# A change to a kernel

A Trainium2 kernel in raw Bass. Each change is traced through the code before it is run; then its result is given, and at the end why.

## The inputs

From the reference program:

~~~python
kernel_name = 'mk_gnn_resnorm_d2_gnn_r32_9633d2'
~~~

The reference program's inputs, by name, type and shape:

~~~text
x: float32 [3125, 16]
src: int32 [100000]
dst: int32 [100000]
L0_gnn_W1: float32 [64, 32]
L0_gnn_b1: float32 [64]
L0_gnn_W2: float32 [16, 64]
L0_gnn_b2: float32 [16]
L1_gnn_W1: float32 [16, 32]
L1_gnn_b1: float32 [32]
L1_gnn_gamma: float32 [32]
L1_gnn_beta: float32 [32]
L1_gnn_W2: float32 [32, 16]
L1_gnn_b2: float32 [16]
~~~

## The kernel

This version passes the check below. Parts that the changes do not touch are left out, as marked.

~~~python
import concourse.bass as bass
from concourse import mybir
from contextlib import ExitStack
F32 = mybir.dt.float32
BF16 = mybir.dt.bfloat16
F16 = mybir.dt.float16
I32 = mybir.dt.int32
ALU = mybir.AluOpType
ACT = mybir.ActivationFunctionType
AX = mybir.AxisListType
SP = mybir.EngineType.SP
DVE = mybir.EngineType.DVE
P = 128
N_NODES = 3125
N_EDGES = 100000
D = 16
HID0 = 64
HID1 = 32
LO = 8
NB = -(-(N_NODES + 1) // LO)
NT = -(-NB // P)
TAIL = NB - (NT - 1) * P
PAD = N_NODES
QLO = 64
NQ = -(-(NB * LO) // QLO)
G = 4
NCH = -(-N_EDGES // (P * G)) * G
NG = NCH // G
RT = -(-NCH // P)
HG = 16
LN_EPS = 1e-5
WG = 32
WH = 16
NH = 2 * NG
LANES = 128
NHI = -(-NB * LO // LANES)
NKEY = NHI * WH
NA = NB * LO + WH
NBLK = 7
BLK = -(-NB * LO // NBLK)
WROW = 2 * HID0 + D
SPLIT = 3
PIECES = 8
KSRC = 6 * D
KDST = SPLIT * WG
YS = PIECES * D // 2
FROW = YS + D
NPAIR = NG // 2
SLOTS = 4
TURNS = NPAIR // SLOTS
GP = 2
FRING = 16
MAX_COUNT = 256
KR = (N_NODES - (NT - 1) * P * LO) // LO
def gnn(nc, x, src, dst, w0_in, b0_in, w0_out, b0_out, w1, b1, gamma, beta, w2, b2, consts, out):
    with ExitStack() as ctx:
        def sb(name, shape, dt=F32):
            return ctx.enter_context(nc.sbuf_tensor(name, shape, dt))
        def sem(name):
            return ctx.enter_context(nc.semaphore(name))
# ... lines 61 to 78 left out
        h_base = sb("h_base", [P, NH], I32)
# ... lines 80 to 82 left out
        zeros = sb("zeros", [P, P])
# ... lines 84 to 104 left out
        t_n = sb("t_n", [P, NT * LO, D])
        st = sb("st", [P, 4, NT * LO])
        al = sb("al", [P, NB])
        h_al = sb("h_al", [P, 2, NB])
        hc_al = sb("hc_al", [P, 2, NB])
        bn = sb("bn", [P, 8])
        stage = ExitStack()
        def esb(name, shape, dt=F32):
            return stage.enter_context(nc.sbuf_tensor(name, shape, dt))
        lo_stage = esb("lo_stage", [P, 16])
        oh_lo = esb("oh_lo", [P, 8, 2, LANES], BF16)
        oh_key = esb("oh_key", [P, 4, 2, NKEY], BF16)
        cnt_stage = esb("cnt_stage", [P, 4, NKEY], BF16)
        stage.close()
        y_hl = esb("y_hl", [P, NHI, D])
        r_hl = esb("r_hl", [P, NHI, D])
        y3 = esb("y3", [P, NHI, 3, D], BF16)
        agg3 = esb("agg3", [3 * D, NBLK * BLK])
        ctx.enter_context(stage.pop_all())
        room = ExitStack()
        stage = room
        node_i = esb("node_i", [P, 2, NCH], I32)
        a_f = esb("a_f", [P, 2, NCH])
        b_f = esb("b_f", [P, 2, NCH])
        dst_rel = esb("dst_rel", [P, NCH])
        f_win = esb("f_win", [P, 2 * SLOTS, WROW], BF16)
        stage = ExitStack()
# ... lines 132 to 159 left out
        prod = esb("prod", [P, G * 2, D])
# ... lines 161 to 164 left out
        dots = esb("dots", [P, G * 2])
        oh_a = esb("oh_a", [P, 2, G * 2, LO])
        m8 = esb("m8", [P, 2, G * 2, LO, D])
        RING = 4
        oh_b = esb("oh_b", [P, RING, NB])
        stage.close()
        f_rows = esb("f_rows", [P, SLOTS, 2 * G, FROW + D])
        f_stage = esb("f_stage", [P, SLOTS, 2 * G], I32)
        f_xT = esb("f_xT", [P, 2, G * P], BF16)
        f_ohT = esb("f_ohT", [P, 2 * SLOTS, G * P], BF16)
        f_dst = esb("f_dst", [P, 2 * SLOTS, G * P], BF16)
        f_hid = esb("f_hid", [P, 2, G * P])
        f_sq = esb("f_sq", [P, 2, 4 * G, D])
# ... lines 178 to 182 left out
        f_dots = esb("f_dots", [P, 4 * G])
        f_oha = esb("f_oha", [P, 2 * G, LO])
        f_m8 = esb("f_m8", [P, 2, 2 * G, LO, D])
        f_ohd = esb("f_ohd", [P, 2, 2 * G, WG])
        f_ohb = esb("f_ohb", [P, FRING, NB])
        acc_dst = esb("acc_dst", [D, NB * LO + WG])
        stage.close()
        room.close()
        counts = sb("counts", [P, NHI, NA], BF16)
        counts_f = counts[:, :, :].rearrange("p h n -> p (h n)").bitcast(F32)
        NZ = NHI * NA // 2
        ZP = NZ // 3
        hist_d = nc.dram_tensor("hist_d", (2, NQ * QLO), F32, kind="Internal").ap()
        table = [nc.dram_tensor(f"table{k}", (NB * LO, w), F32, kind="Internal").ap()
                 for k, w in enumerate((2 * D, D, D))]
        f_table = nc.dram_tensor("f_table", (NB * LO, FROW), F32, kind="Internal").ap()
        w_rows = nc.dram_tensor("w_rows", (SPLIT, NB * LO + WG, WROW), BF16, kind="Internal").ap()
        dst_d = nc.dram_tensor("dst_d", (NCH * P,), BF16, kind="Internal").ap()
        g_base_d = nc.dram_tensor("g_base_d", (NG,), I32, kind="Internal").ap()
        h_base_d = nc.dram_tensor("h_base_d", (NH,), I32, kind="Internal").ap()
        banks = [ctx.enter_context(nc.psum_tensor(f"bank{i}", [P, 512], F32)) for i in range(8)]
# ... lines 204 to 222 left out
        dve_fast = sem("dve_fast")
# ... lines 224 to 256 left out
        acc_ready = [sem(f"acc_ready{k}") for k in range(4)]
        al_ready = [sem(f"al_ready{k}") for k in range(5)]
        nl_ready = [sem(f"nl_ready{k}") for k in range(4)]
        root_in = [sem(f"root_in{k}") for k in range(3)]
        root_out = [sem(f"root_out{k}") for k in range(3)]
# ... lines 262 to 304 left out
        zeroed = sem("zeroed")
# ... lines 306 to 308 left out
        c_ps = sem("c_ps")
        dst_added = sem("dst_added")
        c_sb = sem("c_sb")
        c_added = sem("c_added")
# ... lines 313 to 317 left out
        PROJ_OUT = 16 * (2 * SPLIT + 1)
# ... lines 319 to 321 left out
            def load(dst_ap, src_ap, which=None):
                which = which or loaded
                n_loads[which] = n_loads.get(which, 0) + 16
                nc.sync.dma_start(dst_ap, src_ap).then_inc(which, 16)
# ... lines 326 to 391 left out
            def store_table(k, tile):
                sync.wait_ge(tab_ready[k], 1 if k else 2)
                nc.sync.dma_start(table[k][0:m, :].rearrange("(t b a) f -> b t (a f)", b=P, a=LO),
                                  tile[:, 0:NT - 1, :]).then_inc(tab_out[k], 16)
                nc.sync.dma_start(table[k][m:NB * LO, :].rearrange("(b a) f -> b (a f)", a=LO),
                                  tile[0:TAIL, NT - 1, :]).then_inc(tab_out[k], 16)
# ... lines 398 to 414 left out
                def windows(i, slots):
                    n = 2 * len(slots)
                    _, bases = nc.values_load_multi_w_load_instructions(
                        g_base[0:1, bass.ds(i * (2 * SLOTS) + GP, n)], engines=(SP,), min_val=0, max_val=NB * LO - 1)
                    for q in range(n):
                        sync.wait_ge(f_front, i * (2 * SLOTS) + q + 1)
                        sync.nop(nofuse=True)
                        nc.sync.dma_start(f_win[0:KDST, q, :], w_rows[:, bass.ds(bases[q], WG), :]).then_inc(f_in[q], 16)
                        nc.sync.dma_start(f_dst[0:KDST, q, :],
                                          dst_d[bass.ds(i * (2 * SLOTS * G * P) + q * G * P, G * P)].unsqueeze(0)
                                          .to_broadcast([KDST, G * P])).then_inc(f_in[q], 16)
# ... lines 426 to 446 left out
        def _(pool):
# ... lines 448 to 452 left out
            for t in range(NT):
                w = min(P, NB - t * P)
                k = slice(t * LO, (t + 1) * LO)
                nc.gpsimd.tensor_tensor(w_proj_f[0:w, k, :], w_proj_f[0:w, k, :], part_t[0:w, 0, k, :], ALU.subtract).then_inc(pool_step, 1)
                pool.wait_ge(pool_step, 3 * t + 1)
                nc.gpsimd.tensor_copy(part_t[0:w, 1, k, :], w_proj_f[0:w, k, :]).then_inc(pool_step, 1)
                pool.wait_ge(pool_step, 3 * t + 2)
                nc.gpsimd.tensor_tensor(part_t[0:w, 2, k, :], w_proj_f[0:w, k, :], part_t[0:w, 1, k, :], ALU.subtract).then_inc(pool_step, 1)
            pool.wait_ge(pool_step, 3 * NT)
            nc.gpsimd.memset(no_rows[:, :], 0.0).then_inc(parts_ready, 1)
            pool.wait_ge(parts, 1)
            pool.wait_ge(f_tab_out, 32)
# ... lines 465 to 467 left out
            with pool.If(fast > 0):
                for _ in range(SLOTS):
                    pool.sem_inc(f_free, 1)
                def gather(i, m):
                    j = i * SLOTS + m
                    pool.wait_ge(f_free, j + 1)
                    nc.gpsimd.tensor_copy(f_stage[:, m, :], node_i[:, 0, bass.ds(j * (2 * G), 2 * G)]).then_inc(f_staged, 1)
                    pool.wait_ge(f_staged, j + 1)
                    pool.nop(nofuse=True)
                    for c in range(2 * G):
                        nc.gpsimd.indirect_dma_start(
                            out=f_rows[:, m, c, 0:FROW], out_offset=None, in_=f_table,
                            in_offset=bass.IndirectOffsetOnAxis(ap=f_stage[:, m, c:c + 1], axis=0)
                        ).then_inc(f_gath[m], 16)
                with pool.Fori(0, TURNS) as i:
                    for m in range(SLOTS):
                        gather(i, m)
                for m in range(NPAIR - TURNS * SLOTS):
                    gather(TURNS, m)
                pool.wait_ge(acc_ready[3], 1)
                pool.wait_ge(dst_added, 1)
                nc.gpsimd.memset(counts_f[:, 0:ZP], 0.0).then_inc(zeroed, 1)
                for _ in range(8):
                    pool.sem_inc(c_lo, 1)
                with pool.Fori(0, NH // 8) as i:
                    pool.wait_ge(c_lo, i * 8 + 8)
                    pool.nop(nofuse=True)
                    nc.gpsimd.tensor_copy(lo_stage[:, :], lo_f[:, bass.ds(i * 16, 16)]).then_inc(c_los, 1)
                    pool.wait_ge(c_los, i + 1)
                    pool.nop(nofuse=True)
                    for r in range(8):
                        pool.wait_ge(c_ps, i * 8 + r + 1)
                        pool.nop(nofuse=True)
                        nc.gpsimd.tensor_scalar(oh_lo[:, r, 0, :], iota_k[:, 0:LANES], lo_stage[:, 2 * r:2 * r + 1], None,
                                                ALU.is_equal).then_inc(c_lo, 1)
            with pool.Else():
                for u in range(2):
                    pool.sem_inc(g_free_dve, 1)
                with pool.Fori(0, NG // 2) as i:
                    for u in range(2):
                        pool.wait_ge(turned, 2 * i + u + 1)
                        nc.gpsimd.tensor_copy(idx_stage[:, u, :, :],
                                              node_i[:, :, bass.ds(i * (2 * G) + u * G, G)]).then_inc(staged, 1)
                        pool.wait_ge(staged, 2 * i + u + 1)
                        pool.nop(nofuse=True)
# ... lines 513 to 520 left out
                for k in range(2):
# ... lines 522 to 524 left out
                    with pool.Fori(0, NG // 2) as i:
                        for u in range(2):
                            pool.wait_ge(l_free[k], 2 * i + u + 1)
                            nc.gpsimd.tensor_copy(idx_stage[:, u, 0, :],
                                                  node_i[:, 0, bass.ds(i * (2 * G) + u * G, G)]).then_inc(l_staged[k], 1)
                            pool.wait_ge(l_staged[k], 2 * i + u + 1)
                            pool.nop(nofuse=True)
# ... lines 532 to 537 left out
        def _(act):
            def front(n, u):
                act.wait_ge(turned, 2 * n + u + 1)
                nc.scalar.activation(xT[:, u, :], p_tr[u][0:64, :], ACT.Copy).then_inc(x_ready, 1)
                act.wait_ge(pre_ready, 2 * n + u - 1)
                nc.scalar.activation(hidT[:, u, :], p_hid[u][:, :], ACT.Relu,
                                     bias=bias_hid[:, 0:1]).then_inc(hid_ready, 1)
            act.wait_ge(xa_ps, 1)
            nc.scalar.activation(xa[:, :], misc[:, 0:NB], ACT.Copy).then_inc(xa_sb, 1)
            for t in range(NT):
                w = min(P, NB - t * P)
                for h in range(2):
                    k = t * LO + 4 * h
                    act.wait_ge(proj_ps, 2 * t + h + 1)
                    ps = p_tr[h][0:w, :].rearrange("p (a n) -> p a n", a=4)
                    nc.scalar.activation(w_table[0:w, 0, k:k + 4, 0:2 * HID0], ps, ACT.Copy)
                    nc.scalar.activation(w_proj_f[0:w, k:k + 4, :], ps, ACT.Copy).then_inc(win_w, 1)
            act.wait_ge(deg_ready, 1)
            nc.scalar.activation(dinv[:, :, :], dinv[:, :, :], ACT.Sqrt).then_inc(deg_root, 1)
            act.wait_ge(loaded, n_loads[loaded])
            act.wait_ge(flag_ready, 1)
            act.wait_ge(proj_out, PROJ_OUT)
            act.wait_ge(f_tab_out, 32)
            act.wait_ge(tab_out[0], 32)
            fast = act.value_load(flag[0:1, 0:1], min_val=0, max_val=1)
            def rows_out(i, m):
                j = i * SLOTS + m
                for gg in range(2):
                    act.wait_ge(f_turned, j * 2 + gg + 1)
                    turned_b = p_tr[gg][:, 0:G * P // 2].bitcast(BF16)
                    nc.scalar.activation(f_xT[0:KSRC, gg, :], turned_b[0:KSRC, :], ACT.Copy)
                    nc.scalar.activation(f_ohT[KSRC:P, 2 * (m % SLOTS) + gg, :], turned_b[KSRC:P, :], ACT.Copy).then_inc(f_xready, 1)
            def fast_front(i, m, ahead=True):
                j, w = i * SLOTS + m, m % 2
                for gg in range(2):
                    act.wait_ge(f_pre, j * 2 + gg + 1)
                    nc.scalar.activation(f_hid[:, gg, :], p_hid[gg][:, :], ACT.Relu,
                                         bias=bias_hid[:, 0:1]).then_inc(f_relu, 1)
                if ahead:
                    rows_out(i, m + 1)
                act.wait_ge(f_ref, j + 1)
                nc.scalar.activation(f_rows[:, m, :, FROW:FROW + D],
                                     p_ref[w][:, 4 * G * D:6 * G * D].rearrange("p (c f) -> p c f", f=D), ACT.Copy).then_inc(f_sqr, 1)
                act.wait_ge(f_sqd, j + 1)
                nc.scalar.activation(f_sq[:, w, :, :], p_ref[w][:, 0:4 * G * D].rearrange("p (c f) -> p c f", f=D),
                                     ACT.Square).then_inc(f_sqr, 1)
            with act.If(fast > 0):
                rows_out(0, 0)
                with act.Fori(0, TURNS) as i:
                    for m in range(SLOTS):
                        fast_front(i, m)
                for m in range(NPAIR - TURNS * SLOTS):
                    fast_front(TURNS, m, TURNS * SLOTS + m + 1 < NPAIR)
                def counts_out(i):
                    for r in range(8):
                        act.wait_ge(c_ps, i * 8 + r + 9)
                        act.nop(nofuse=True)
                        act.wait_ge(c_added, i * 8 + r + 1)
                        nc.scalar.activation(cnt_stage[:, r % 4, :], banks[r][:, 0:NKEY], ACT.Copy).then_inc(c_sb, 1)
                with act.Fori(0, NH // 8) as i:
                    counts_out(i)
            with act.Else():
                with act.Fori(0, NG // 2) as i:
                    front(i + 1, 0)
                    front(i + 1, 1)
            def root(k):
                act.wait_ge(root_in[k], 1)
                nc.scalar.activation(st[:, 2, :], st[:, 2, :], ACT.Sqrt).then_inc(root_out[k], 1)
            def product(k):
                with act.If(fast > 0):
                    for blk in range(1, NBLK, 2):
                        act.wait_ge(sp_ps[k], blk + 1)
                        nc.scalar.activation(agg3[:, blk * BLK:(blk + 1) * BLK], banks[blk][0:3 * D, 0:BLK],
                                             ACT.Copy).then_inc(sp_act[k], 1)
            root(0)
            product(0)
            act.wait_ge(root_in[1], 1)
            nc.scalar.activation(bn[:, 3:4], bn[:, 3:4], ACT.Sqrt).then_inc(root_out[1], 1)
            act.wait_ge(bn_ready, 1)
            for h in range(2):
                nc.scalar.activation(h_al[:, h, :], hc_al[:, h, :], ACT.Relu, scale=bn[:, 5:6],
# ... lines 619 to 622 left out
        def _(vec):
            counted = {dve: 0, dve_fast: 0, dve_general: 0}
            def step(ins, at=None, on=dve):
                counted[on] += 1
                ins.then_inc(on, 1)
                vec.wait_ge(on, counted[on] if at is None else at[0] * at[1] + counted[on])
            def tick(ins, on):
                counted[on] += 1
                ins.then_inc(on, 1)
            def settle(on, at=None):
                vec.wait_ge(on, counted[on] if at is None else at[0] * at[1] + counted[on])
            V = nc.vector
            def cover(tiles):
                for tile, value in tiles:
                    ins = V.memset(tile[tuple(slice(None) for _ in tile.shape)], value)
                return ins
# ... lines 639 to 671 left out
            def part_of_node(mask, shift, to):
                if shift is None:
                    step(V.tensor_scalar(part_i[:, :, :], node_i[:, :, :], mask, None, ALU.bitwise_and))
                else:
                    step(V.tensor_scalar(part_i[:, :, :], node_i[:, :, :], shift, None, ALU.logical_shift_right))
                step(V.tensor_copy(to[:, :, :], part_i[:, :, :]))
# ... lines 678 to 759 left out
            def bcast(t):
                return t.unsqueeze(2).to_broadcast([P, G * 2, D])
# ... lines 762 to 796 left out
            def one_hots(n, r0, sides, chunk, ready, used):
                for c in range(G):
                    for s in sides:
                        r = r0 % RING
                        vec.wait_ge(used, n + r0)
                        V.tensor_scalar(oh_b[:, r, :], iota_b, b_f[:, s, bass.ds(chunk + c, 1)], None,
                                        ALU.is_equal).then_inc(ready, 1)
                        r0 += 1
                return r0
            def fb(t):
                return t.unsqueeze(2).to_broadcast([P, 4 * G, D])
            def dst_one_hots(i, m, gg):
                q, turn = 2 * (m % SLOTS) + gg, i + m // SLOTS
                vec.wait_ge(f_in[q], turn * 32 + 32)
                V.tensor_scalar(f_ohT[0:KDST, q, :], f_dst[0:KDST, q, :], lane32[0:KDST, :], None, ALU.is_equal).then_inc(f_ohdt, 1)
            def add_window(j, w, gg, base):
                vec.wait_ge(f_wadd, j * 2 + gg + 1)
                k = 2 * (1 - w) + gg
                V.tensor_tensor(acc_dst[:, bass.ds(base, WG)], acc_dst[:, bass.ds(base, WG)],
                                misc[0:D, k * WG:(k + 1) * WG], ALU.add).then_inc(f_wadd, 1)
            def src_one_hot(j, m, c):
                vec.wait_ge(f_ohu, j * (2 * G) + c + 1)
                V.tensor_scalar(f_ohb[:, (m * 2 * G + c) % FRING, :], iota_b, b_f[:, 0, bass.ds(j * (2 * G) + c, 1)], None,
                                ALU.is_equal).then_inc(f_oh, 1)
# ... lines 821 to 878 left out
            def add_bases(i, n):
                _, bases = nc.values_load_multi_w_load_instructions(
                    g_base[0:1, bass.ds(i * (2 * SLOTS), n)], engines=(DVE,), min_val=0, max_val=NB * LO - 1)
                return bases
            def half_one_hots(i, r):
                h = i * 8 + r
                vec.wait_ge(c_ps, h + 5)
                for c in range(2):
                    V.tensor_scalar(oh_key[:, r % 4, c, :], iota_h[:, :], key_f[:, bass.ds(h * 2 + c, 1)], None,
                                    ALU.is_equal)
                V.tensor_scalar(oh_lo[:, r % 8, 1, :], iota_h[:, 0:LANES], lo_f[:, bass.ds(h * 2 + 1, 1)], None,
                                ALU.is_equal).then_inc(c_key, 1)
            def half_add(i, r, base):
                h = i * 8 + r
                vec.wait_ge(c_sb, h + 9)
                vec.wait_ge(c_added, h + 4)
                V.tensor_tensor(counts[:, :, bass.ds(base, WH)], counts[:, :, bass.ds(base, WH)],
                                cnt_stage[:, r % 4, :].rearrange("p (h d) -> p h d", d=WH), ALU.add).then_inc(c_added, 1)
            def half_bases(i):
                _, bases = nc.values_load_multi_w_load_instructions(
                    h_base[0:1, bass.ds(i * 8, 8)], engines=(DVE,), min_val=0, max_val=NB * LO - 1)
                return bases
            def nodes_from(bank, on):
                w = (NT - 1) * LO
                V.tensor_copy(s_n[:, 0:w, :], bank[:, 0:w * D].rearrange("p (c f) -> p c f", f=D))
                step(V.tensor_copy(s_n[0:TAIL, w:w + LO, :],
                                   bank[0:TAIL, w * D:(w + LO) * D].rearrange("p (c f) -> p c f", f=D)), on=on)
            def to_nodes(k):
                vec.wait_ge(acc_ready[k], 1)
                V.tensor_copy(al[:, :], acc[:, 0:NB]).then_inc(al_ready[k], 1)
                vec.wait_ge(nl_ready[k], 1)
                nodes_from(misc, dve_general)
            FSP = 9
            SPG = 13
            with vec.If(fast > 0):
                step(V.memset(acc_dst[:, :], 0.0), on=dve_fast)
                for _ in range(2):
                    vec.sem_inc(f_done, 1)
                    vec.sem_inc(f_sqd, 1)
                vec.sem_inc(f_wadd, 1)
                for m in range(2):
                    for gg in range(2):
                        dst_one_hots(0, m, gg)
                before = counted[dve_fast]
                with vec.Fori(0, TURNS) as i:
                    bases = add_bases(i, 2 * SLOTS)
                    for m in range(SLOTS):
                        fast_pair(i, m, True, bases[2 * m:2 * m + 2], (i, SLOTS * FSP))
                assert counted[dve_fast] == before + SLOTS * FSP, counted[dve_fast] - before
                counted[dve_fast] = before + TURNS * SLOTS * FSP
# ... lines 929 to 933 left out
                for gg in range(2):
                    add_window(NPAIR, NPAIR % 2, gg, bases[2 * rest + gg])
                vec.wait_ge(acc_ready[3], 1)
                V.tensor_copy(al[:, :], acc[:, 0:NB]).then_inc(al_ready[0], 1)
                vec.wait_ge(nl_ready[0], 1)
                nodes_from(misc, dve_fast)
                vec.wait_ge(dst_nl, 1)
                w = (NT - 1) * LO
                V.tensor_tensor(s_n[:, 0:w, :], s_n[:, 0:w, :], p_ref[0][:, 0:w * D].rearrange("p (c f) -> p c f", f=D), ALU.add)
                V.tensor_tensor(s_n[0:TAIL, w:w + LO, :], s_n[0:TAIL, w:w + LO, :],
                                p_ref[0][0:TAIL, w * D:(w + LO) * D].rearrange("p (c f) -> p c f", f=D),
                                ALU.add).then_inc(dst_added, 1)
                vec.wait_ge(dst_added, 1)
                V.memset(counts_f[:, ZP:NZ], 0.0)
                vec.wait_ge(zeroed, 1)
                for _ in range(4):
                    vec.sem_inc(c_added, 1)
                half_one_hots(0, 0)
                half_one_hots(0, 1)
                with vec.Fori(0, NH // 8 - 1) as i:
                    bases = half_bases(i)
                    for r in range(8):
                        half_one_hots(i, r + 2)
                        half_add(i, r, bases[r])
                i = NH // 8 - 1
                bases = half_bases(i)
                for r in range(8):
                    if r < 6:
                        half_one_hots(i, r + 2)
                    half_add(i, r, bases[r])
                step(V.memset(y_hl[:, :, :], 0.0), on=dve_fast)
            with vec.Else():
                step(V.tensor_copy(bias_rep[:, :, :].rearrange("p (g s) f -> p g (s f)", s=2),
                                   bias_ref[:, :, :].rearrange("p s f -> p (s f)").unsqueeze(1).to_broadcast([P, 2 * G, 2 * D])), on=dve_general)
                before = counted[dve_general]
                with vec.Fori(0, NG // 2) as i:
                    for u in range(2):
# ... lines 971 to 976 left out
            def nbc(t):
                return t.unsqueeze(2).to_broadcast([P, NT * LO, D])
            def layer_norm(k, to, last=None):
                step(V.tensor_reduce(st[:, 0, :], s_n[:, :, :], AX.X, ALU.add))
                step(V.tensor_scalar(st[:, 1, :], st[:, 0, :], 1.0 / D, None, ALU.mult))
                step(V.tensor_tensor(s_n[:, :, :], s_n[:, :, :], nbc(st[:, 1, :]), ALU.subtract))
                step(V.tensor_tensor(t_n[:, :, :], s_n[:, :, :], s_n[:, :, :], ALU.mult))
                step(V.tensor_reduce(st[:, 0, :], t_n[:, :, :], AX.X, ALU.add))
                V.tensor_scalar(st[:, 2, :], st[:, 0, :], 1.0 / D, LN_EPS, ALU.mult, ALU.add).then_inc(root_in[k], 1)
                vec.wait_ge(root_out[k], 1)
                step(V.reciprocal(st[:, 3, :], st[:, 2, :]))
                ins = V.tensor_tensor(to[:, :, :], s_n[:, :, :], nbc(st[:, 3, :]), ALU.mult)
                if last is None:
                    step(ins)
                else:
                    ins.then_inc(last, 1)
            step(V.tensor_tensor(s_n[:, :, :], s_n[:, :, :], d0, ALU.mult))
            step(V.tensor_tensor(s_n[:, :, :], s_n[:, :, :], x_n[:, :, :], ALU.add))
            step(V.scalar_tensor_tensor(s_n[:, :, :].rearrange("p c f -> p (c f)"),
                                        s_n[:, :, :].rearrange("p c f -> p (c f)"), 0.0,
                                        x_n[:, :, :].rearrange("p c f -> p (c f)"), ALU.max, ALU.add))
            layer_norm(0, x1_n)
            V.tensor_tensor(y_n[:, :, :], x1_n[:, :, :], d1, ALU.mult).then_inc(tab_ready[1], 1)
            vec.wait_ge(tab_ready[1], 1)
            def aggregate(k):
                with vec.Fori(0, NG // 2) as i:
                    for u in range(2):
                        chunk = i * (2 * G) + u * G
                        V.tensor_tensor(oh_a[:, u, 0:G, :], a_f[:, 1, bass.ds(chunk, G)].unsqueeze(2).to_broadcast([P, G, LO]),
                                        iota_b[:, 0:LO].unsqueeze(1).to_broadcast([P, G, LO]), ALU.is_equal).then_inc(l_oha[k], 1)
                        vec.wait_ge(l_oha[k], i * 2 + u + 1)
                        vec.wait_ge(l_gathered[k][u], i * (16 * G) + 16 * G)
                        V.tensor_tensor(m8[:, u, 0:G, :, :], oh_a[:, u, 0:G, :].unsqueeze(3).to_broadcast([P, G, LO, D]),
                                        g_xy[:, u, :, 0, 0:D].unsqueeze(2).to_broadcast([P, G, LO, D]),
                                        ALU.mult).then_inc(l_ready[k], 1)
                        vec.wait_ge(l_ready[k], 2 * i + u + 1)
                        V.tensor_copy(st[0:1, 0, 0:1], st[0:1, 1, 0:1]).then_inc(l_free[k], 1)
                        one_hots(i * (2 * G) + 1, u * G, (1,), chunk, l_oh[k], l_ohu[k])
            def product(k):
                vec.wait_ge(hl_in[k], 32)
                step(V.tensor_copy(y3[:, :, 0, :], y_hl[:, :, :]), on=dve_fast)
                step(V.tensor_tensor(r_hl[:, :, :], y_hl[:, :, :], y3[:, :, 0, :], ALU.subtract), on=dve_fast)
                step(V.tensor_copy(y3[:, :, 1, :], r_hl[:, :, :]), on=dve_fast)
                V.tensor_tensor(y3[:, :, 2, :], r_hl[:, :, :], y3[:, :, 1, :], ALU.subtract).then_inc(y3_ready[k], 1)
                for blk in range(0, NBLK, 2):
                    vec.wait_ge(sp_ps[k], blk + 1)
                    V.tensor_copy(agg3[:, blk * BLK:(blk + 1) * BLK], banks[blk][0:3 * D, 0:BLK]).then_inc(sp_sb[k], 1)
                vec.wait_ge(nl_ready[k + 1], 1)
                nodes_from(misc, dve_fast)
            def sum_over_edges(k):
                with vec.If(fast > 0):
                    product(k)
                with vec.Else():
                    aggregate(k)
                    to_nodes(k + 1)
# ... lines 1032 to 1040 left out
            def zero_padding(t):
                for a in range(N_NODES - (NB - 1) * LO, LO):
                    r = (a - 4) * HID1
                    ins = V.memset(t[r:r + HID1, 1, NB - 1:NB], 0.0)
                step(ins)
# ... lines 1046 to 1076 left out
        def _(pe):
            M = nc.tensor.matmul
# ... lines 1079 to 1114 left out
            def turn(i, m):
                slot, time = m % SLOTS, i + m // SLOTS
                pe.wait_ge(f_gath[slot], time * (16 * 2 * G) + 16 * 2 * G)
                pe.nop(nofuse=True)
                for gg in range(2):
                    out_b = p_tr[gg][:, 0:G * P // 2].bitcast(BF16)
                    for c in range(G):
                        ins = nc.tensor.transpose(out_b[:, c * P:(c + 1) * P],
                                                  f_rows[:, slot, gg * G + c, 0:YS].bitcast(BF16), ident_b[:, :])
                    ins.then_inc(f_turned, 1)
            def fast_front(i, m, ahead=True):
                j, w, slot = i * SLOTS + m, m % 2, m % SLOTS
                for gg in range(2):
                    q = 2 * slot + gg
                    pe.wait_ge(f_ohdt, j * 2 + gg + 1)
                    pe.wait_ge(f_xready, j * 2 + gg + 1)
                    M(p_hid[gg][:, :], w_all[0:KSRC, :], f_xT[0:KSRC, gg, :], start=True, stop=False)
                    M(p_hid[gg][:, :], f_win[:, q, 0:2 * HID0], f_ohT[:, q, :], start=False, stop=True).then_inc(f_pre, 1)
                pe.wait_ge(f_done, j + 1)
                for gg in range(2):
                    q = 2 * slot + gg
                    for c in range(G):
                        k = 4 * G * D + (gg * G + c) * D
                        ins = M(p_ref[w][:, k:k + D], f_ohT[:, q, c * P:(c + 1) * P], f_win[:, q, 2 * HID0:WROW],
                                start=True, stop=True)
                    ins.then_inc(f_front, 1)
                if ahead:
                    turn(i, m + 1)
            def reflections(j, w, c):
                if c == 0:
                    M(p_ref[w][:, 0:4 * G * D], ones3[:, :], bias3[:, :], start=True, stop=False, skip_group_check=True)
                if c % G == 0:
                    pe.wait_ge(f_relu, j * 2 + c // G + 1)
                ins = M(p_ref[w][:, c * 2 * D:(c + 1) * 2 * D], f_hid[:, c // G, (c % G) * P:(c % G + 1) * P], w_ref[:, :],
                        start=False, stop=(c == 2 * G - 1), skip_group_check=True)
                if c == 2 * G - 1:
                    ins.then_inc(f_ref, 1)
            def scatter_windows(j, w):
                pe.wait_ge(f_mready, j + 1)
                for gg in range(2):
                    k = 2 * w + gg
                    for c in range(gg * G, gg * G + G):
                        ins = M(misc[0:D, k * WG:(k + 1) * WG], f_msg[:, w, 2 * c + 1, :], f_ohd[:, w, c, :],
                                start=(c % G == 0), stop=(c % G == G - 1))
                ins.then_inc(f_winps, 1)
            def scatter_chunk(j, m, c):
                pe.wait_ge(f_oh, j * (2 * G) + c + 1)
                M(acc[:, 0:NB], f_m8[:, m % 2, c, :, :].rearrange("p a f -> p (a f)"), f_ohb[:, (m * 2 * G + c) % FRING, :],
                  start=False, stop=False, skip_group_check=True).then_inc(f_ohu, 1)
            def count_half(i, r):
                h = i * 8 + r
                pe.wait_ge(c_sb, h + 1)
                pe.wait_ge(c_lo, h + 9)
                pe.wait_ge(c_key, h + 1)
                for c in range(2):
                    ins = M(banks[r][:, 0:NKEY], oh_lo[:, r, c, :], oh_key[:, r % 4, c, :], start=(c == 0), stop=(c == 1))
                ins.then_inc(c_ps, 1)
            def front(n, u):
                pe.wait_ge(gathered[u], n * (16 * 2 * G))
                pe.nop(nofuse=True)
                for c in range(G):
                    ins = nc.tensor.transpose(p_tr[u][0:64, c * P:(c + 1) * P],
                                              g_xy[:, u, c, :, :].rearrange("p s f -> p (s f)"), ident)
                ins.then_inc(turned, 1)
                pe.wait_ge(x_ready, 2 * n + u - 1)
                M(p_hid[u][:, :], w_hid[:, :], xT[:, u, :], start=True, stop=True).then_inc(pre_ready, 1)
                pe.wait_ge(v_taken, 2 * n + u - 1)
                pe.wait_ge(hid_ready, 2 * n + u - 1)
                for c in range(G):
                    ins = M(p_ref[u][:, c * 2 * D:(c + 1) * 2 * D], hidT[:, u, c * P:(c + 1) * P], w_ref[:, :],
                            start=True, stop=True)
                ins.then_inc(ref_ready, 1)
            def scatter(n, u, i):
                pe.wait_ge(m_ready, 2 * n + u - 1)
                for c in range(2 * G):
                    k = u * 2 * G + c
                    r = k % RING
                    pe.wait_ge(oh_ready, i * (2 * 2 * G) + k + 1)
                    ins = M(acc[:, 0:NB], m8[:, u, c, :, :].rearrange("p a f -> p (a f)"), oh_b[:, r, :],
                            start=False, stop=False, skip_group_check=True)
                    ins.then_inc(oh_used, 1)
            def clear():
                return M(acc[:, 0:NB], zeros[:, :], iota_b, start=True, stop=False, skip_group_check=True)
            def close(k):
                M(acc[:, 0:NB], zeros[:, :], iota_b, start=False, stop=True, skip_group_check=True).then_inc(acc_ready[k], 1)
            def to_tiles(bank, src_t, done):
                for t in range(NT):
                    w = min(P, NB - t * P)
                    ins = nc.tensor.transpose(bank[0:w, t * P:(t + 1) * P], src_t[:, t * P:t * P + w], ident)
                ins.then_inc(done, 1)
            pe.wait_ge(flag_ready, 1)
            fast = pe.value_load(flag[0:1, 0:1], min_val=0, max_val=1)
            with pe.If(fast > 0):
# ... lines 1208 to 1219 left out
                def front_and_scatter(i, m, ahead=True):
                    j = i * SLOTS + m
                    fast_front(i, m, ahead)
                    scatter_windows(j - 2, m % 2)
                    for c in range(2 * G):
                        scatter_chunk(j - 2, m - 2, c)
                        reflections(j, m % 2, c)
# ... lines 1227 to 1236 left out
                close(3)
                pe.wait_ge(f_wadd, NG + 3)
                for t in range(NT):
                    w = min(P, NB - t * P)
                    for a in range(LO):
                        k = t * P * LO + a
                        ins = nc.tensor.transpose(p_ref[0][0:w, (t * LO + a) * D:(t * LO + a + 1) * D],
                                                  acc_dst[:, k:k + LO * (w - 1) + 1:LO], ident[0:D, 0:D])
                ins.then_inc(dst_nl, 1)
                pe.wait_ge(al_ready[0], 1)
                to_tiles(misc, al, nl_ready[0])
                for _ in range(8):
                    pe.sem_inc(c_ps, 1)
                    pe.sem_inc(c_sb, 1)
                with pe.Fori(0, NH // 8) as i:
                    for r in range(8):
                        count_half(i, r)
            with pe.Else():
                clear()
                for r in range(RING):
                    pe.sem_inc(oh_used, 1)
                for u in range(2):
                    pe.sem_inc(turned, 1)
# ... lines 1260 to 1273 left out
            def aggregate(k):
                clear()
                for r in range(RING):
                    pe.sem_inc(l_ohu[k], 1)
                with pe.Fori(0, NG // 2) as i:
                    for u in range(2):
                        pe.wait_ge(l_ready[k], 2 * i + u + 1)
                        for c in range(G):
                            j = u * G + c
                            r = j % RING
                            pe.wait_ge(l_oh[k], i * (2 * G) + j + 1)
                            ins = M(acc[:, 0:NB], m8[:, u, c, :, :].rearrange("p a f -> p (a f)"), oh_b[:, r, :],
                                    start=False, stop=False, skip_group_check=True)
                            ins.then_inc(l_ohu[k], 1)
                close(k + 1)
            def product(k):
                pe.wait_ge(y3_ready[k], 1)
                if k == 0:
                    pe.wait_ge(c_added, NH + 4)
                for blk in range(NBLK):
                    for hi in range(NHI):
                        ins = M(banks[blk][0:3 * D, 0:BLK], y3[:, hi, :, :].rearrange("p s f -> p (s f)"),
                                counts[:, hi, blk * BLK:(blk + 1) * BLK], start=(hi == 0), stop=(hi == NHI - 1))
                    ins.then_inc(sp_ps[k], 1)
                pe.wait_ge(sp_sb[k], (NBLK + 1) // 2)
                pe.wait_ge(sp_act[k], NBLK // 2)
                for t in range(NT):
                    w = min(P, NB - t * P)
                    for a in range(LO):
                        n0 = t * P * LO + a
                        ins = M(misc[0:w, (t * LO + a) * D:(t * LO + a + 1) * D], agg3[:, n0:n0 + LO * (w - 1) + 1:LO],
                                same_feat[0:3 * D, :], start=True, stop=True)
                ins.then_inc(nl_ready[k + 1], 1)
            def sum_over_edges(k):
                with pe.If(fast > 0):
                    product(k)
                with pe.Else():
                    aggregate(k)
                    pe.wait_ge(al_ready[k + 1], 1)
                    to_tiles(misc, al, nl_ready[k + 1])
# ... lines 1314 to 1334 left out
def kernel(**inputs):
# ... lines 1336 to 1341 left out
    shape_consts = _np.concatenate([
        _np.eye(P), lane[:, None] % HID1 == lane[None, :] % HID1, lane[:, None] % 32,
        lane[:, None] % D == _np.arange(D)[None, :],
        lane[:, None] // (SPLIT * D) == _np.arange(SPLIT)[None, :], _np.tile(_np.arange(NKEY), (P, 1)),
# ... lines 1346 to 1355 left out
    for name, a in given.items():
        a = _np.ascontiguousarray(a)
        arrays[f"in_{name}"] = a
        args.append(nc.dram_tensor(f"in_{name}", a.shape, _mybir.dt.from_np(a.dtype), kind="ExternalInput").ap())
    args.append(nc.dram_tensor("out_0", (N_NODES, D), F32, kind="ExternalOutput").ap())
# ... lines 1361 to 1364 left out
~~~

## The check

Each version is built for the chip and then run in the instruction-level simulator with its race detector on. The run must end, and the outputs must be finite and agree with the reference within bounds. A version can fail by a data race, a semaphore race, a deadlock, NaN or inf, wrong values, a read of memory that it has not written, or a refusal by the build. The simulator fills memory that was never written with NaN and refuses most reads of bytes that still belong to an earlier tile.

## Change 1, to the kernel above

~~~diff
--- before.py
+++ after.py
@@ -1,6 +1,7 @@
 import concourse.bass as bass
 from concourse import mybir
 from contextlib import ExitStack
+import math
 F32 = mybir.dt.float32
 BF16 = mybir.dt.bfloat16
 F16 = mybir.dt.float16
@@ -108,18 +109,22 @@
         h_al = sb("h_al", [P, 2, NB])
         hc_al = sb("hc_al", [P, 2, NB])
         bn = sb("bn", [P, 8])
+        y_hl = t_n[:, 0:NHI, :]
+        r_hl = hc_al[:, :, :].rearrange("p h b -> p (h b)")[:, 0:NHI * D].rearrange("p (h f) -> p h f", f=D)
+        y3 = (h_al[:, :, :].rearrange("p h b -> p (h b)")[:, 0:NHI * SPLIT * D // 2].bitcast(BF16)
+              .rearrange("p (h s f) -> p h s f", s=SPLIT, f=D))
         stage = ExitStack()
+        words = {}
         def esb(name, shape, dt=F32):
+            size = (2 if dt in (BF16, F16) else 4) * math.prod(shape[1:])
+            words[stage] = words.get(stage, 0) + -(-size // 64) * 16
             return stage.enter_context(nc.sbuf_tensor(name, shape, dt))
+        agg3 = esb("agg3", [3 * D, NBLK * BLK])
+        stage.close()
         lo_stage = esb("lo_stage", [P, 16])
         oh_lo = esb("oh_lo", [P, 8, 2, LANES], BF16)
         oh_key = esb("oh_key", [P, 4, 2, NKEY], BF16)
         cnt_stage = esb("cnt_stage", [P, 4, NKEY], BF16)
-        stage.close()
-        y_hl = esb("y_hl", [P, NHI, D])
-        r_hl = esb("r_hl", [P, NHI, D])
-        y3 = esb("y3", [P, NHI, 3, D], BF16)
-        agg3 = esb("agg3", [3 * D, NBLK * BLK])
         ctx.enter_context(stage.pop_all())
         room = ExitStack()
         stage = room
@@ -168,6 +173,7 @@
         RING = 4
         oh_b = esb("oh_b", [P, RING, NB])
         stage.close()
+        words[stage] = 0
         f_rows = esb("f_rows", [P, SLOTS, 2 * G, FROW + D])
         f_stage = esb("f_stage", [P, SLOTS, 2 * G], I32)
         f_xT = esb("f_xT", [P, 2, G * P], BF16)
@@ -186,12 +192,14 @@
         f_ohd = esb("f_ohd", [P, 2, 2 * G, WG])
         f_ohb = esb("f_ohb", [P, FRING, NB])
         acc_dst = esb("acc_dst", [D, NB * LO + WG])
+        edge_words = words[room] + words[stage]
         stage.close()
         room.close()
         counts = sb("counts", [P, NHI, NA], BF16)
         counts_f = counts[:, :, :].rearrange("p h n -> p (h n)").bitcast(F32)
-        NZ = NHI * NA // 2
-        ZP = NZ // 3
+        words_end = NHI * NA // 2
+        share = edge_words // 2
+        shares = ((0, share), (share, share + share // 2), (share + share // 2, edge_words))
         hist_d = nc.dram_tensor("hist_d", (2, NQ * QLO), F32, kind="Internal").ap()
         table = [nc.dram_tensor(f"table{k}", (NB * LO, w), F32, kind="Internal").ap()
                  for k, w in enumerate((2 * D, D, D))]
@@ -486,7 +494,7 @@
                     gather(TURNS, m)
                 pool.wait_ge(acc_ready[3], 1)
                 pool.wait_ge(dst_added, 1)
-                nc.gpsimd.memset(counts_f[:, 0:ZP], 0.0).then_inc(zeroed, 1)
+                nc.gpsimd.memset(counts_f[:, shares[0][0]:shares[0][1]], 0.0).then_inc(zeroed, 1)
                 for _ in range(8):
                     pool.sem_inc(c_lo, 1)
                 with pool.Fori(0, NH // 8) as i:
@@ -560,6 +568,9 @@
             act.wait_ge(f_tab_out, 32)
             act.wait_ge(tab_out[0], 32)
             fast = act.value_load(flag[0:1, 0:1], min_val=0, max_val=1)
+            def clear_counts(k):
+                a, b = shares[k]
+                nc.scalar.activation(counts_f[:, a:b], zeros[:, 0:1].to_broadcast([P, b - a]), ACT.Copy).then_inc(zeroed, 1)
             def rows_out(i, m):
                 j = i * SLOTS + m
                 for gg in range(2):
@@ -588,6 +599,18 @@
                         fast_front(i, m)
                 for m in range(NPAIR - TURNS * SLOTS):
                     fast_front(TURNS, m, TURNS * SLOTS + m + 1 < NPAIR)
+                act.wait_ge(acc_ready[3], 1)
+                act.wait_ge(dst_added, 1)
+                clear_counts(1)
+            with act.Else():
+                with act.Fori(0, NG // 2) as i:
+                    front(i + 1, 0)
+                    front(i + 1, 1)
+            def root(k):
+                act.wait_ge(root_in[k], 1)
+                nc.scalar.activation(st[:, 2, :], st[:, 2, :], ACT.Sqrt).then_inc(root_out[k], 1)
+            def build_counts():
+                clear_counts(2)
                 def counts_out(i):
                     for r in range(8):
                         act.wait_ge(c_ps, i * 8 + r + 9)
@@ -596,15 +619,10 @@
                         nc.scalar.activation(cnt_stage[:, r % 4, :], banks[r][:, 0:NKEY], ACT.Copy).then_inc(c_sb, 1)
                 with act.Fori(0, NH // 8) as i:
                     counts_out(i)
-            with act.Else():
-                with act.Fori(0, NG // 2) as i:
-                    front(i + 1, 0)
-                    front(i + 1, 1)
-            def root(k):
-                act.wait_ge(root_in[k], 1)
-                nc.scalar.activation(st[:, 2, :], st[:, 2, :], ACT.Sqrt).then_inc(root_out[k], 1)
             def product(k):
                 with act.If(fast > 0):
+                    if k == 0:
+                        build_counts()
                     for blk in range(1, NBLK, 2):
                         act.wait_ge(sp_ps[k], blk + 1)
                         nc.scalar.activation(agg3[:, blk * BLK:(blk + 1) * BLK], banks[blk][0:3 * D, 0:BLK],
@@ -888,16 +906,14 @@
                                     ALU.is_equal)
                 V.tensor_scalar(oh_lo[:, r % 8, 1, :], iota_h[:, 0:LANES], lo_f[:, bass.ds(h * 2 + 1, 1)], None,
                                 ALU.is_equal).then_inc(c_key, 1)
+            def half_base(i, r):
+                return vec.value_load(h_base[0:1, bass.ds(i * 8 + r, 1)], min_val=0, max_val=NB * LO - 1)
             def half_add(i, r, base):
                 h = i * 8 + r
                 vec.wait_ge(c_sb, h + 9)
                 vec.wait_ge(c_added, h + 4)
                 V.tensor_tensor(counts[:, :, bass.ds(base, WH)], counts[:, :, bass.ds(base, WH)],
                                 cnt_stage[:, r % 4, :].rearrange("p (h d) -> p h d", d=WH), ALU.add).then_inc(c_added, 1)
-            def half_bases(i):
-                _, bases = nc.values_load_multi_w_load_instructions(
-                    h_base[0:1, bass.ds(i * 8, 8)], engines=(DVE,), min_val=0, max_val=NB * LO - 1)
-                return bases
             def nodes_from(bank, on):
                 w = (NT - 1) * LO
                 V.tensor_copy(s_n[:, 0:w, :], bank[:, 0:w * D].rearrange("p (c f) -> p c f", f=D))
@@ -911,7 +927,6 @@
             FSP = 9
             SPG = 13
             with vec.If(fast > 0):
-                step(V.memset(acc_dst[:, :], 0.0), on=dve_fast)
                 for _ in range(2):
                     vec.sem_inc(f_done, 1)
                     vec.sem_inc(f_sqd, 1)
@@ -919,6 +934,8 @@
                 for m in range(2):
                     for gg in range(2):
                         dst_one_hots(0, m, gg)
+                V.memset(acc_dst[:, :], 0.0)
+                step(V.memset(counts_f[:, edge_words:words_end], 0.0), on=dve_fast)
                 before = counted[dve_fast]
                 with vec.Fori(0, TURNS) as i:
                     bases = add_bases(i, 2 * SLOTS)
@@ -944,24 +961,6 @@
                                 p_ref[0][0:TAIL, w * D:(w + LO) * D].rearrange("p (c f) -> p c f", f=D),
                                 ALU.add).then_inc(dst_added, 1)
                 vec.wait_ge(dst_added, 1)
-                V.memset(counts_f[:, ZP:NZ], 0.0)
-                vec.wait_ge(zeroed, 1)
-                for _ in range(4):
-                    vec.sem_inc(c_added, 1)
-                half_one_hots(0, 0)
-                half_one_hots(0, 1)
-                with vec.Fori(0, NH // 8 - 1) as i:
-                    bases = half_bases(i)
-                    for r in range(8):
-                        half_one_hots(i, r + 2)
-                        half_add(i, r, bases[r])
-                i = NH // 8 - 1
-                bases = half_bases(i)
-                for r in range(8):
-                    if r < 6:
-                        half_one_hots(i, r + 2)
-                    half_add(i, r, bases[r])
-                step(V.memset(y_hl[:, :, :], 0.0), on=dve_fast)
             with vec.Else():
                 step(V.tensor_copy(bias_rep[:, :, :].rearrange("p (g s) f -> p g (s f)", s=2),
                                    bias_ref[:, :, :].rearrange("p s f -> p (s f)").unsqueeze(1).to_broadcast([P, 2 * G, 2 * D])), on=dve_general)
@@ -996,6 +995,7 @@
                                         s_n[:, :, :].rearrange("p c f -> p (c f)"), 0.0,
                                         x_n[:, :, :].rearrange("p c f -> p (c f)"), ALU.max, ALU.add))
             layer_norm(0, x1_n)
+            V.memset(y_hl, 0.0)
             V.tensor_tensor(y_n[:, :, :], x1_n[:, :, :], d1, ALU.mult).then_inc(tab_ready[1], 1)
             vec.wait_ge(tab_ready[1], 1)
             def aggregate(k):
@@ -1012,12 +1012,29 @@
                         vec.wait_ge(l_ready[k], 2 * i + u + 1)
                         V.tensor_copy(st[0:1, 0, 0:1], st[0:1, 1, 0:1]).then_inc(l_free[k], 1)
                         one_hots(i * (2 * G) + 1, u * G, (1,), chunk, l_oh[k], l_ohu[k])
+            def build_counts():
+                for _ in range(4):
+                    vec.sem_inc(c_added, 1)
+                vec.wait_ge(zeroed, 3)
+                half_one_hots(0, 0)
+                half_one_hots(0, 1)
+                with vec.Fori(0, NH // 8 - 1) as i:
+                    for r in range(8):
+                        half_one_hots(i, r + 2)
+                        half_add(i, r, half_base(i, r))
+                i = NH // 8 - 1
+                for r in range(8):
+                    if r < 6:
+                        half_one_hots(i, r + 2)
+                    half_add(i, r, half_base(i, r))
             def product(k):
                 vec.wait_ge(hl_in[k], 32)
                 step(V.tensor_copy(y3[:, :, 0, :], y_hl[:, :, :]), on=dve_fast)
                 step(V.tensor_tensor(r_hl[:, :, :], y_hl[:, :, :], y3[:, :, 0, :], ALU.subtract), on=dve_fast)
                 step(V.tensor_copy(y3[:, :, 1, :], r_hl[:, :, :]), on=dve_fast)
                 V.tensor_tensor(y3[:, :, 2, :], r_hl[:, :, :], y3[:, :, 1, :], ALU.subtract).then_inc(y3_ready[k], 1)
+                if k == 0:
+                    build_counts()
                 for blk in range(0, NBLK, 2):
                     vec.wait_ge(sp_ps[k], blk + 1)
                     V.tensor_copy(agg3[:, blk * BLK:(blk + 1) * BLK], banks[blk][0:3 * D, 0:BLK]).then_inc(sp_sb[k], 1)
@@ -1245,12 +1262,6 @@
                 ins.then_inc(dst_nl, 1)
                 pe.wait_ge(al_ready[0], 1)
                 to_tiles(misc, al, nl_ready[0])
-                for _ in range(8):
-                    pe.sem_inc(c_ps, 1)
-                    pe.sem_inc(c_sb, 1)
-                with pe.Fori(0, NH // 8) as i:
-                    for r in range(8):
-                        count_half(i, r)
             with pe.Else():
                 clear()
                 for r in range(RING):
@@ -1286,9 +1297,17 @@
                                     start=False, stop=False, skip_group_check=True)
                             ins.then_inc(l_ohu[k], 1)
                 close(k + 1)
+            def build_counts():
+                for _ in range(8):
+                    pe.sem_inc(c_ps, 1)
+                    pe.sem_inc(c_sb, 1)
+                with pe.Fori(0, NH // 8) as i:
+                    for r in range(8):
+                        count_half(i, r)
             def product(k):
                 pe.wait_ge(y3_ready[k], 1)
                 if k == 0:
+                    build_counts()
                     pe.wait_ge(c_added, NH + 4)
                 for blk in range(NBLK):
                     for hi in range(NHI):
~~~

### Trace

1. The hunks in order.
 - `math` import.
 - `y_hl` becomes a view of `t_n`, `r_hl` of `hc_al`, `y3` of `h_al`. `agg3` now shares space with `lo_stage`, `oh_lo`, `oh_key`, `cnt_stage`. `esb` sums `words`.
 - `words[stage] = 0` before the fast buffers.
 - `edge_words` and `shares` replace `NZ`, `ZP`.
 - Pool clears share 0.
 - ACT gains `clear_counts`. Share 1 is cleared at the end of the fast branch and share 2 in `build_counts`, which also holds `counts_out`.
 - DVE loads bases singly. The `acc_dst` memset moves after `dst_one_hots` and is joined by a memset of the counts tail. The count loop moves into `product(0)`, and the `y_hl` memset follows `layer_norm(0)`.
 - PE moves its presets and count loop into `product(0)`.

2. Sizes. NB = 391, NB*LO = 3128, NHI = 25, NKEY = 400, NT = 4, BLK = 447.
 - `y_hl` needs 25 of 32 rows of `t_n`.
 - `r_hl` needs 400 of 782 words.
 - `y3` needs 25*3*16/2 = 600 of 782 words, and its bitcast gives 1200 bf16 = 25*3*16.
 - `agg3` is 3129*4 = 12516 bytes. The four staging tensors over it take 64 + 4096 + 6400 + 3200 = 13760 bytes and stay allocated, so `agg3` does not run past them.
 - The footprint shrinks by about 4 KiB, so space is no issue.

3. Does `edge_words` cover everything under `counts`? `room` holds 1568*3 + 784 + 576 = 6064 words. The printed fast buffers add 3072 + 32 + 512 + 2048 + 2048 + 1024 + 512 + 16 + 64 + 2048 + 512 + 6256 + 3160 = 21304. Lines 178 to 182 add a little, which `esb` also counts. `words_end` = 25*3144/2 = 39300, so the tail is non-empty at roughly 27,000 to 30,000 upward. Each size is rounded up to 64 bytes; padding no coarser than that makes the sum an upper bound. `counts` starts where `room` started, since both stacks close first. The shares (0,s), (s,s+s//2), (s+s//2,edge) and the tail cover all 39300 words without overlap.

4. Can the early tail memset strike a live buffer? The fast buffers end below `edge_words`. General-branch buffers are not used when `fast` holds. Setup buffers of lines 132 to 159 may reach there. The memset now follows `dst_one_hots`, whose `vec.wait_ge(f_in[q], turn * 32 + 32)` needs windows loaded from `w_rows`, which the projection parts filled. The placement of those buffers and the waits of the first window loads are left out. No printed line shows an overlap. `acc_dst` is first used by `add_window`, after the `step` that waits for the tail memset and follows it on the in-order queue.

5. Are the late clears ordered after the edge work? Pool and ACT both wait `acc_ready[3]` (all scatters closed) and `dst_added` (acc_dst transposed and added). `dst_added` comes from DVE after every `add_window`, so `f_win`, `f_msg` and `f_ohd` are spent. The gather DMAs were awaited by PE through `f_gath`. ACT's own `f_sq` and `f_rows` writes were awaited by DVE before the messages. Share 2 comes later on ACT and inherits both waits. That closes it.

6. Is ACT's clear legal? `zeros[:, 0:1].to_broadcast([P, b - a])` is an fp32 SBUF source with step 0, and the output is fp32 SBUF of about 7,000 words; the Trainium skill's ScalarE page gives 64K as the SBUF free limit. `zeros` was filled long before, for PE's `clear`. `Copy` yields bit-zero words, hence zero bf16 pairs.

7. `zeroed`: Pool adds 1, ACT adds 2. DVE waits `zeroed, 3`, the total, so no partial set meets it. Does anything block share 2? ACT passes `root(0)`, fed by DVE's `root_in[0]` before the wait. DVE reaches the wait only after y3, which needs `hl_in[0]`, not ACT's counts. No cycle follows.

8. Count pipeline, h = 0. PE waits `y3_ready[0]`, then presets `c_ps` and `c_sb` to 8. Pool, parked in its fast branch with `c_lo` = 8, stages `lo_stage` and waits `c_ps` 1. DVE presets `c_added` to 4 and waits `c_ps` 5, met by the preset. PE waits `c_sb` 1, `c_lo` 9, `c_key` 1, and raises `c_ps` to 9. ACT waits `c_ps` 9 and `c_added` 1, and raises `c_sb` to 9. DVE waits `c_sb` 9, `c_added` 4, and raises it to 5.
 Middle, h = 8: PE needs `c_sb` 9, the release of bank 0, and Pool needs `c_ps` 9, its previous `oh_lo[0]` reader. ACT at h = 4 needs `c_added` 5, the release of `cnt_stage[0]`.
 Last, h = 391: ACT needs `c_ps` 400 = 8 + 392, and `c_added` ends at 396 = NH + 4, PE's wait. DVE runs 48 trips plus a tail of 8, with one-hots 0 to 391.

9. Could `c_added`, preset before `zeroed`, release something early? It releases only ACT's writes to `cnt_stage`; `half_add` comes after the `zeroed` wait. PE presets both of its semaphores before its first matmul, so the later increments cannot precede them.

10. PSUM. The counts write banks 0 to 7. `y3_ready[0]` comes after DVE has read `misc` and `p_ref[0]`, with the al copy earlier still. ACT's last PSUM reads fed the messages. The product then starts at `c_added` NH + 4, after ACT emptied every bank. The moved block loses no ordering.

11. `agg3` against staging: its writers wait `sp_ps`, raised by PE after `c_added` reached 396 and after its in-order reads of `oh_lo` and `oh_key`. Pool's reads of `lo_stage` precede its `c_lo` increments, which PE awaited. Closed by `pe.wait_ge(c_added, NH + 4)`.

12. New aliases. `t_n`: in `layer_norm(0)` its last reader is a stepped reduce. `V.memset(y_hl, 0.0)` then precedes on DVE the instruction that raises `tab_ready[1]`, and the reload into `y_hl` goes through the table that waits on it. For k = 1, hi = 24 has only 56 real rows; whatever stands in the other 72 is finite and meets zero counts. `h_al` and `hc_al`: ACT's Relu follows `bn_ready`, causally after `nl_ready[1]`, when PE has finished with `y3`. The second `y3` follows the table-2 load, made from the hidden layer. The printed lines show no later reader of either; lines 1046 to 1076 are left out.

13. Bases. `half_base` makes eight single loads in the loop and eight in the tail, matching the earlier number of values. Index i*8+r reaches 391 = NH - 1. `act.value_load` in the passing code has the same form, and a dynamic column appears in the multi-load. The counter `dve_fast` loses one increment and its wait together; the assert measures only the loop.

14. No fault stands. The riskiest access is DVE's early memset of `counts_f[:, edge_words:words_end]`, closed as far as printed by the 64-byte rounding and the `f_in` waits. The other risk is an unseen use of `h_al` or `hc_al`. The forecast is a pass.

Verdict before the run: it passes the check (chance of passing: 82 in 100).

### Result

The version passed the check.

## Why change 1 passed

A near version failed with a data race:

~~~text
RaceCondition: Single-core race (core 0)
WRITE(cnt_stage) without proper synchronization with prior op WRITE(counts) which is DVE instruction #3156, but this WRITE is only synchronized with DVE instructions through #3155.
Prior Instruction I-2820 : DVE TensorTensor out=[dt.bfloat16@counts_set:R[DVE_tmp_2823][[78600, 128], [3144, 25], [1, 16]]] in=[dt.bfloat16@counts_set:R[DVE_tmp_2823][[78600, 128], [3144, 25], [1, 16]], dt.bfloat16@cnt_stage_set:[[1600, 128], [1, 400]]] op=AluOpType.add  update:S[c_added]++1
[cut]
~~~

From that version to this one:

~~~diff
--- before.py
+++ after.py
@@ -120,10 +120,10 @@
             words[stage] = words.get(stage, 0) + -(-size // 64) * 16
             return stage.enter_context(nc.sbuf_tensor(name, shape, dt))
+        agg3 = esb("agg3", [3 * D, NBLK * BLK])
+        stage.close()
         lo_stage = esb("lo_stage", [P, 16])
         oh_lo = esb("oh_lo", [P, 8, 2, LANES], BF16)
         oh_key = esb("oh_key", [P, 4, 2, NKEY], BF16)
         cnt_stage = esb("cnt_stage", [P, 4, NKEY], BF16)
-        stage.close()
-        agg3 = esb("agg3", [3 * D, NBLK * BLK])
         ctx.enter_context(stage.pop_all())
         room = ExitStack()
~~~

The easiest place to break is where `counts` begins relative to the staging buffers. `room` opens after `ctx.enter_context(stage.pop_all())`, and `counts` is placed where `room` began, so `counts` starts after whatever that stack still holds. Here `agg3` is allocated first, `stage.close()` frees it, and `lo_stage`, `oh_lo`, `oh_key` and `cnt_stage` are laid over it and stay held. They take 64 + 4096 + 6400 + 3200 = 13760 bytes, against 7 * 447 * 4 = 12516 for `agg3`, so `counts` begins past both.

The near version closed the staging and kept only `agg3`. `counts` then began about 1.2 KiB before the end of `cnt_stage`, inside its last two 800-byte slots. The message shows this: a `WRITE(cnt_stage)` against a DVE `WRITE(counts)`, synchronized only through the instruction before. ACT's wait `c_added, i * 8 + r + 1`, with the preset of 4, guarantees only adds through h - 4. Its wait `c_ps, i * 8 + r + 9` reaches further: through PE's `c_key` wait it covers DVE up to the one-hots of h, and the DVE compute instruction right after those is the add of h - 2, so that add is likely the unordered one.

The earlier passing kernel also kept the later group, but `y_hl`, `r_hl`, `y3` and `agg3` came to 18116 bytes, more than the staging. The rule that buffers live together need disjoint bytes, and that buffers used one after the other may share bytes only if their uses are ordered, comes from the code and the message. `agg3` over the staging is ordered by `pe.wait_ge(c_added, NH + 4)`.

The trace in hindsight. Step 2 decided it: it has 12516 against 13760 bytes and notes that the staging tensors "stay allocated". It drew the conclusion for `agg3` only and did not say that `counts` must begin beyond `cnt_stage`, which is what the near run tests; step 11 then ordered `agg3` against the staging. Step 14 ranked the early tail memset as riskiest, while the near failure lay in the allocation order. Steps 4, 5, 10 and 12 rest partly on left-out lines: setup buffers, `fast_pair`, and later uses of `h_al` and `hc_al`. The pass settles those doubts for the simulated run; a chip run is not run.

To carry over. When buffers are moved between two groups that share space through a closed stack, and the next buffer is live together with buffers of both, add up both groups and check that the one left allocated is the larger, because the next buffer starts at its end.
